# A change to a kernel

A Trainium2 kernel in Tile. Each change is traced through the code before it is run; then its result is given, and at the end why.

## The reference

~~~python
import numpy as np
import jax
import jax.numpy as jnp
def _softmax(x, axis=-1):
    return jax.nn.softmax(x, axis=axis)
def _gelu(x):
    return jax.nn.gelu(x, approximate=True)
def _silu(x):
    return jax.nn.silu(x)
def _sigmoid(x):
    return jax.nn.sigmoid(x)
def _layernorm(x, axis=-1, eps=1e-05):
    m = jnp.mean(x, axis=axis, keepdims=True)
    v = jnp.var(x, axis=axis, keepdims=True)
    return (x - m) / jnp.sqrt(v + eps)
def _scatter_add(tgt, idx, src, axis=0):
    return tgt.at[idx].add(src)
def _segment_sum(src, seg, n):
    return jax.ops.segment_sum(src, seg, n)
kernel_name = 'mk_cond_resid_d1_seqx_r2_4806c4'
def setup_inputs(seed: int=0):
    np.random.seed(seed)
    _w = jnp.asarray
    def _rec_inputs():
        import jax
        import jax.numpy as jnp
        _rk = jax.random.key(seed)
        x = 0.000341 + 1 * jax.random.normal(jax.random.fold_in(_rk, 1), (4, 1024, 512), jnp.float32)
        _lenS = 1024 - jax.random.randint(jax.random.fold_in(_rk, 7), (4,), 0, max(1, 1024 // 4) + 1, jnp.int32)
        _lenS2 = 1024 - jax.random.randint(jax.random.fold_in(_rk, 8), (4,), 0, max(1, 1024 // 4) + 1, jnp.int32)
        cond_512 = -0.003599 + 1.01223 * jax.random.normal(jax.random.fold_in(_rk, 11), (4, 256), jnp.float32)
        return (x, cond_512)
    x, cond_512 = _rec_inputs()
    def _L0_cond_setup():
        import jax, jax.numpy as jnp
        import numpy as np
        B, L, D = (8, 1024, 512)
        key = jax.random.key(seed)
        k0, k1, k2, k3 = jax.random.split(key, 4)
        hidden0 = jax.random.normal(k0, (B, D // 2), dtype=jnp.float32)
        hidden1 = jax.random.normal(k1, (B, D // 2), dtype=jnp.float32)
        x = jax.random.normal(k2, (B, L, D), dtype=jnp.float32)
        W = jax.random.normal(k3, (3 * D, D), dtype=jnp.float32) * (1.0 / np.sqrt(3 * D))
        b = jnp.zeros((D,), dtype=jnp.float32)
        return {'hidden0': hidden0, 'hidden1': hidden1, 'x': x, 'W': W, 'b': b}
    _L0_cond_all = _L0_cond_setup()
    _L0_cond_in = {k: v for k, v in _L0_cond_all.items() if k in ('W', 'b')}
    del _L0_cond_all
    return {'x': x, 'cond_512': cond_512, 'L0_cond_W': _L0_cond_in['W'], 'L0_cond_b': _L0_cond_in['b']}
def reference(x, cond_512, L0_cond_W, L0_cond_b):
    import jax
    import jax.numpy as jnp
    def _L0_cond_ref(hidden0, hidden1, x, W, b):
        import jax, jax.numpy as jnp
        import numpy as np
        B, L, D = (8, 1024, 512)
        hidden = jnp.concatenate([hidden0, hidden1], axis=-1)
        x_mean = jnp.mean(x, axis=1, keepdims=True)
        ones_L = jnp.ones((1, L, 1), dtype=x.dtype)
        fused = jnp.concatenate([x, x_mean * ones_L, hidden[:, None, :] * ones_L], axis=-1)
        relation = jax.nn.relu(jnp.einsum('bld,do->blo', fused, W) + b)
        return relation
    x = x + _L0_cond_ref(cond_512, cond_512, x, L0_cond_W, L0_cond_b)
    return x
_drawn_inputs = setup_inputs
def setup_inputs(seed=0):
    import zlib
    import numpy as np
    out = dict(_drawn_inputs(seed))
    spreads = {'L0_cond_b': (0.0, 0.1)}
    factors = {}
    for name, (base, spread) in spreads.items():
        noise = np.random.default_rng([zlib.crc32(name.encode()), seed]).standard_normal(out[name].shape)
        drawn = base * np.exp(spread * noise) if base else spread * noise
        out[name] = jnp.asarray(drawn.astype(out[name].dtype))
    for name, factor in factors.items():
        out[name] = (out[name] * factor).astype(out[name].dtype)
    return out
~~~

## The kernel

This version passes the check below.

~~~python
from contextlib import ExitStack
import concourse.bass as bass
import concourse.tile as tile
from concourse import mybir
from concourse._compat import with_exitstack
from concourse.masks import make_identity
F32 = mybir.dt.float32
F32R = mybir.dt.float32r
BF16 = mybir.dt.bfloat16
AF = mybir.ActivationFunctionType
ALU = mybir.AluOpType
AX = mybir.AxisListType
PSUM = bass.MemoryType.PSUM
WAYS = "KKKKKKKKKKKKBBBBBBIIIIIIIIIIIIII"
ORDER = """
X0.1 X0.0 fill relu W1.0 fill W1.1 fill W0.1 fill W0.0 fill W2.1 fill y1.1@d y1.0@p W2.0 fill X0.2 y0.2@d y0.0@p
y0.1@a T1.0 T1.1 C T0.1 T0.2 h1.1 T0.3 wh1@d Z3.1 T1.2 h0.1 T0.0 T1.3 l1.1@d h1.0 p0.1.0 Z3.0 wl1@p l0.1@d wh0r@a
p1.1.0 l1.0@d Z3.3 p0.1.1 wh0l@d h0.2 p1.1.1 h0.0 l0.2@d Z3.2 p1.0.1 h0.3 l0.0@d p1.0.0 h1.2 wl0r@p p0.0.0 wh3@d
h1.3 p0.1.2 wh2@a p1.1.2 l1.2@d V wl0l@d p0.0.1 p0.3.0 wl3@d Z4.3 p1.3.0 p1.0.2 y3.0@p y2.0@a p0.0.2 l1.3@d p0.2.0
Z4.2 l0.3@d p1.2.1 wl2@d p1.3.1 p0.2.1 p1.2.0 T2.0 B T2.1 T2.2 Z4.1 h2.0 T2.3 p0.3.1 l2.0@d h2.2 p0.3.2 p0.2.2 t3
Z4.0 h2.1 p3.0 h2.3 l2.1@d t1 p2.0 l2.2@d l2.3@d p2.1 T3.1 p3.2 T3.2 p2.3 h3.1 T3.3 p1.3.2 l3.1@p p3.3 T3.0 h3.3 M1
p2.2 K0@d M0 h3.0 p1.2.2 l3.3@d h3.2 p4.1 Z5.2 K1@a l3.0@d p5.1 to0 K2@a l3.2@d p5.3 Z5.0 ac1@p ac0@d p6.0 t2 t0
Z5.3 p7.3 g0.1 p6.1 g0.0 Z5.1 p5.0 d0.0 p5.2 T4.1 p7.0 T4.0 d0.1 g1.0 T4.3 p3.1 K5@a Z6.0 T4.2 p6.2 d1.0 as0 p6.3
h4.1 m0.0 Z6.2 h4.3 p4.3 l4.1@p m0.1 g1.1 p7.2 m0.2 Z6.3 K3@a l4.3@p p4.2 m0.3 g2.0 p10.1 Z6.1 h4.0 d2.0 p8.1 f0
l4.0@d K6@a Z7.0 p7.1 fa0 d1.1 p4.0 vh0 Z7.2 h4.2 p8.3 vl0 g2.1 p8.0 T5.3 K4@a d2.1 l4.2@d p11.0 T5.2 pb0 p11.3
bc0@a T5.1 h5.3 p11.2 b1@p T5.0 as1 p8.2 Z8.1 h5.1 p9.2 Z7.3 l5.3@p h5.0 l5.1@d Z7.1 p10.2 Z8.0 h5.2 l5.0@d p9.0
K7@a l5.2@d to1 Z8.3 K8@a p9.1 b2@p T6.3 r1@a p9.3 T6.1 Z8.2 p12.3 b0@p T6.0 K9@a h6.3 p10.0 T6.2 h6.1 p12.2 m1.0
l6.3@p Z9.1 h6.0 m1.1 p13.3 X1.0 h6.2 Z9.2 b5@p m1.2 p11.1 r0@a m1.3 p10.3 X3.1 K11@a F0@p l6.2@d p13.0 f1 l6.0@d
K10@a X1.1 p12.1 Z9.3 g3.0 l6.1@p T7.0 p16.2 fa1 Z9.0 p14.0 b6@p T7.3 vh1 p14.3 T7.1 h7.3 p15.1 vl1 h7.0 p12.0 T7.2
h7.1 p16.3 l7.3@d h7.2 l7.1@p pb1 T8.3 p14.2 bc1@a to2 as2 p15.3 K12 b4@p p15.2 m2.0 p16.1 m2.1 F1@p r4@a p13.2 m2.2
r2@a p17.1 m2.3 F2@p S1 X4.1 T8.1 p14.1 f2 p13.1 fa2 h8.1 F4@p S2 X5.0 p16.0 vh2 K13 S0 r5@a p17.3 S4 vl2 X5.1 F5@p
p17.0 l7.2@d K14 pb2 p17.2 bc2@a l8.1@p T8.2 S5 P18 p15.0 X2.0 l7.0@d X3.0 P19 p18.2 d3.0 K16 X4.0 h8.2 p19.0 T9.1
X2.1 g3.1 p19.1 b3@p T8.0 r12@a K17 p18.1 P21 h8.0 d3.1 p19.3 h8.3 l8.0@d X7.0 p19.2 h9.1 l8.2@d l8.3@p p18.0 P22
T9.2 p18.3 r3@a T9.0 h9.2 p21.3 F3@p T9.3 h9.0 p21.2 F19 h9.3 p22.3 K15 S19 as3 to3 S3 p22.1 F18 r16@a l9.1@p p22.2
m3.0 P20 r6@a m3.1 p22.0 F16@p P23 m3.2 p20.0 m3.3 p21.0 b10@p b7@d p20.2 f3 X6.1 fa3 p20.3 b9@p F22 p23.3 vh3 r15@a
l9.3@p vl3 p20.1 S22 r14@a p23.2 p21.1 pb3 F21 p23.0 bc3@a F14@d P24 p23.1 P27 p24.0 F23 r13@a p24.1 F20 P26 S23
p27.2 X6.0 P28 l9.2@d S20 r7@a p27.1 S16 r17@a F7@d S21 p26.1 P25 F6@d p24.2 r9@a l9.0@d S6 p27.3 F9@p b8@d p26.3
F15@d F12@p p27.0 p25.1 F27 b11@p p26.0 S27 p24.3 S14 S7 p28.1 S18 F24 S9 p25.3 r8@d P29 F13@d F8@p p28.3 P31r r10@a
F17@d S13 p26.2 r11@a S12 p25.2 X7.1 F26 F11@p S24 p31.0r F10@d S15 p28.0 S26 p31.1r S17 p28.2 p25.0 F28 p29.3 F25
S28 p29.0 S10 P30 S25 p29.1 P31l S11 p31.2r p31.3r p30.3 F31r S31r p30.0 S8 p29.2 p30.1 F29 p30.2 S29 p31.0l F30
p31.2l p31.3l S30 p31.1l F31l S31l
""".split()
@with_exitstack
def kernel_body(
    ctx: ExitStack,
    tc: tile.TileContext,
    x: bass.AP,
    cond: bass.AP,
    W: bass.AP,
    b: bass.AP,
    out: bass.AP,
):
    nc = tc.nc
    B, L, D = x.shape
    H = cond.shape[1]
    P, Q, NQ = 128, 32, 4
    J = D // P
    KH = H // P
    NK = L // P
    NT = B * NK
    LAST = NT - 1
    HALF = D // 2
    S_BUFS, O_BANKS, Z_BUFS, X_SLOTS, PARKS = 14, 5, 3, 6, 12
    E = 2
    UNITS = [(0, 1), (1, 1), (2, 2)] + [(t, 4) for t in range(4, NT, 4)]
    BY_PE = (0, 1, 2)
    Y_PARTS = {0: [(0, 1), (1, 1), (2, 2)], 1: [(0, 2), (2, 2)]}
    W_PARTS = [(0, 1), (1, 1), (2, 2)]
    X_SLOT = [2, 3, 4, 5, 0, 1, 2, 3]
    X_PARTS = {0: [(0, 1), (1, 1), (2, 2)]}
    W_SLOT, COND_SLOT = 0, 1
    big = ctx.enter_context(tc.tile_pool(name="big", bufs=1))
    banks = ctx.enter_context(tc.tile_pool(name="banks", bufs=1, space=PSUM))
    ctx.enter_context(tc.manual_schedule())
    def sb(name, shape, dtype=F32):
        return big.tile(shape, dtype, name=name)
    xs = [sb(f"x{i}", [P, 4, D]) for i in range(X_SLOTS)]
    zs = [sb(f"z{i}", [P, 4 * NQ, P]) for i in range(Z_BUFS)]
    w_hi = sb("w_hi", [P, J, D], F32R)
    w_lo = sb("w_lo", [P, J, D], F32R)
    w_mean = sb("w_mean", [P, J, D])
    his = [sb(f"hi{i}", [P, D], F32R) for i in range(S_BUFS)]
    los = [sb(f"lo{i}", [P, D], F32R) for i in range(S_BUFS)]
    parks = [sb(f"o{i}", [P, D]) for i in range(PARKS)]
    biases = [sb(f"bias{r}", [P, D]) for r in range(B)]
    wc = sb("wc", [P, KH, D])
    turned = [sb(f"xT{i}", [P, D]) for i in range(2)]
    terms = [sb(f"term{i}", [P, D]) for i in range(2)]
    conds = [sb(f"cond{i}", [P, D]) for i in range(2)]
    fold = sb("fold", [P // 2, D])
    v_acc = sb("v_acc", [P, D], F32R)
    b_sb = sb("b_sb", [P, D])
    c_sb = biases[B - 1][:Q, :H]
    ones = sb("ones", [P, P], F32R)
    warm = sb("warm", [P, P], BF16)
    cT = sb("cT", [P, KH, Q])
    sums = sb("sums", [P, B, J, 4])
    tot = sb("tot", [P, B, J])
    pre = sb("pre", [P, J, 2])
    one = sb("one", [P, 1])
    ident = terms[1][:, :P]
    ps_o = [banks.tile([P, D], F32, name=f"po{i}") for i in range(O_BANKS)]
    ps_x = [banks.tile([P, D], F32, name=f"px{i}") for i in range(2)]
    acc = banks.tile([P, D], F32, name="acc")
    nc_of = {"d": nc.vector, "a": nc.scalar, "p": nc.gpsimd}
    xv = x.rearrange("r (k p) d -> r p k d", p=P)
    ov = out.rearrange("r (k p) d -> r p k d", p=P)
    zv = x.rearrange("r (n t) (i d) -> r i t n d", t=Q, i=NQ)
    Wv = W.rearrange("(s a j e) o -> s j a e o", s=3, j=J, e=E)
    nc.vector.memset(warm, 0.0)
    nc.vector.memset(one, 1.0)
    nc.vector.memset(c_sb, 0.0)
    nc.vector.memset(sums, 0.0)
    make_identity(nc, ident)
    nc.gpsimd.memset(b_sb, 0.0)
    nc.gpsimd.memset(ones.bitcast(F32), 1.0)
    def fill():
        nc.tensor.matmul(
            acc, lhsT=warm, rhs=warm.rearrange("p (o d) -> p o d", o=1).to_broadcast([P, 4, P]),
            start=True, stop=True,
        )
    tasks = {}
    def task(name):
        def put(f):
            assert name not in tasks, name
            tasks[name] = f
        return put
    def dma(e, **kw):
        (nc.scalar if e == "a" else nc.sync).dma_start(**kw)
    def x_tile(t):
        return xs[X_SLOT[t // 4]][:, t % 4, :]
    unit_of = [u for u, (_, n) in enumerate(UNITS) for _ in range(n)]
    row_units = [[u for u, (t, _) in enumerate(UNITS) if t // NK == r] for r in range(B)]
    place, used = {}, 0
    for u, (t0, n) in enumerate(UNITS):
        for j in range(J):
            place[u, j] = (used + j * n // 4) % S_BUFS, j * n % 4 * P
        used += n
    def z_of(u):
        return (u - len(BY_PE)) % Z_BUFS
    @task("relu")
    def _(e):
        nc.scalar.activation(one, one, AF.Relu)
    for u, (t0, n) in enumerate(UNITS):
        r, k0 = divmod(t0, NK)
        if u in BY_PE:
            continue
        z = zs[z_of(u)]
        for i in range(NQ):
            @task(f"Z{u}.{i}")
            def _(e, z=z, r=r, i=i, k0=k0, n=n):
                dma(e, out=z[i * Q : (i + 1) * Q, : n * NQ], in_=zv[r, i, :, k0 * NQ : (k0 + n) * NQ, :])
    for i in range(E):
        for part, (j0, n) in enumerate(W_PARTS):
            @task(f"W{part}.{i}")
            def _(e, i=i, j0=j0, n=n):
                dma(e, out=xs[W_SLOT][i::E, j0 : j0 + n], in_=Wv[0, j0 : j0 + n, :, i].rearrange("j a o -> a j o"))
        @task(f"M{i}")
        def _(e, i=i):
            dma(e, out=w_mean[i::E], in_=Wv[1, :, :, i].rearrange("j a o -> a j o"))
    @task("V")
    def _(e):
        dma(
            e, out=xs[COND_SLOT].rearrange("p (s k) o -> p s k o", s=2),
            in_=W[2 * D : 3 * D].rearrange("(s p k) o -> p s k o", p=P, k=KH),
        )
    @task("C")
    def _(e):
        dma(e, out=c_sb[:B], in_=cond)
    @task("B")
    def _(e):
        dma(e, out=b_sb[0:1, :], in_=b.rearrange("(o d) -> o d", o=1))
    for g in range(NT // 4):
        for h, (i, n) in enumerate(X_PARTS.get(g, [(0, 2), (2, 2)])):
            @task(f"X{g}.{h}")
            def _(e, g=g, i=i, n=n):
                r, k = divmod(4 * g + i, NK)
                dma(e, out=xs[X_SLOT[g]][:, i : i + n], in_=xv[r, :, k : k + n, :])
    for j in range(J):
        for h, d in (("", slice(0, D)), ("l", slice(0, HALF)), ("r", slice(HALF, D))):
            @task(f"wh{j}{h}")
            def _(e, j=j, d=d):
                src, dst = xs[W_SLOT][:, j, d], w_hi[:, j, d]
                if e == "a":
                    nc.scalar.activation(dst, src, AF.Copy)
                else:
                    nc_of[e].tensor_copy(dst, src)
            @task(f"wl{j}{h}")
            def _(e, j=j, d=d):
                nc_of[e].tensor_tensor(w_lo[:, j, d], xs[W_SLOT][:, j, d], w_hi[:, j, d].bitcast(F32), ALU.subtract)
    def gathered(t):
        return parks[PARKS - 1 - t]
    for t in range(sum(UNITS[u][1] for u in BY_PE)):
        for h, (j0, n) in enumerate(Y_PARTS.get(t, [(0, J)])):
            @task(f"y{t}.{h}")
            def _(e, t=t, j0=j0, n=n):
                dst = gathered(t).rearrange("p (j a e) -> p j a e", j=J, e=E)[:, j0 : j0 + n]
                src = x_tile(t).rearrange("p (a j e) -> p j a e", j=J, e=E)[:, j0 : j0 + n]
                if e == "a":
                    nc.scalar.activation(dst, src, AF.Copy)
                else:
                    nc_of[e].tensor_copy(dst, src)
    for u, (t0, n) in enumerate(UNITS):
        r = t0 // NK
        s = row_units[r].index(u)
        for j in range(J):
            buf, col = place[u, j]
            m = n * P
            if u == 0:
                xT = ((ps_x[0], ps_x[1], ps_o[4], ps_o[4])[j])[:, j % 2 * m : (j % 2 + 1) * m]
            elif u == 1:
                xT = (acc, ps_o[3])[j // 2][:, j % 2 * m : (j % 2 + 1) * m]
            elif u == 2:
                xT = ps_x[j // 2][:, j % 2 * m : (j % 2 + 1) * m]
            else:
                xT = (turned if j % 2 else ps_x)[j // 2]
            @task(f"T{u}.{j}")
            def _(e, u=u, j=j, t0=t0, n=n, xT=xT):
                if u in BY_PE:
                    for i in range(n):
                        v = gathered(t0 + i)[:, j * P : (j + 1) * P]
                        nc.tensor.transpose(xT[:, i * P : (i + 1) * P], v, ident)
                    return
                nc.vector.transpose(
                    xT.rearrange("p (n t) -> p n t", t=Q),
                    zs[z_of(u)][:, : n * NQ].rearrange("p n (a j e) -> p n j a e", j=J, e=E)[:, :, j],
                )
            @task(f"h{u}.{j}")
            def _(e, r=r, j=j, s=s, xT=xT, buf=buf, col=col, m=m):
                nc.scalar.activation(
                    his[buf][:, col : col + m], xT, AF.Copy, accum_out=sums[:, r, j, s : s + 1]
                )
            @task(f"l{u}.{j}")
            def _(e, xT=xT, buf=buf, col=col, m=m):
                nc_of[e].tensor_tensor(
                    los[buf][:, col : col + m], xT, his[buf][:, col : col + m].bitcast(F32), ALU.subtract
                )
    for q in range(NQ):
        @task(f"t{q}")
        def _(e, q=q):
            nc.vector.transpose(
                cT[q * Q : (q + 1) * Q],
                c_sb.rearrange("r (q a k) -> r q k a", q=NQ, k=KH)[:, q],
            )
    for k in range(KH):
        @task(f"ac{k}")
        def _(e, k=k):
            nc_of[e].tensor_tensor(wc[:, k], xs[COND_SLOT][:, k], xs[COND_SLOT][:, KH + k], ALU.add)
    for r in range(B):
        for k in range(KH):
            @task(f"g{r}.{k}")
            def _(e, r=r, k=k):
                nc.scalar.activation(terms[k], wc[:, k], AF.Copy, scale=cT[:, k, r : r + 1])
            @task(f"d{r}.{k}")
            def _(e, r=r, k=k):
                nc.gpsimd.tensor_tensor(conds[r % 2], conds[r % 2] if k else b_sb, terms[k], ALU.add)
        @task(f"to{r}")
        def _(e, r=r, n=len(row_units[r])):
            add, v = nc.gpsimd.tensor_tensor, sums[:, r]
            if n == 4:
                add(pre, v[:, :, :2], v[:, :, 2:], ALU.add)
                v = pre
            add(tot[:, r], v[:, :, 0], v[:, :, 1], ALU.add)
            nc.gpsimd.tensor_scalar(tot[:, r], tot[:, r], 1.0 / L, None, ALU.mult)
        @task(f"as{r}")
        def _(e, r=r):
            nc.scalar.activation(acc, conds[r % 2], AF.Copy)
        for j in range(J):
            @task(f"m{r}.{j}")
            def _(e, r=r, j=j):
                nc.vector.scalar_tensor_tensor(
                    acc, w_mean[:, j, :], tot[:, r, j : j + 1], acc, ALU.mult, ALU.add
                )
        low, high = slice(0, P // 2), slice(P // 2, P)
        @task(f"f{r}")
        def _(e, low=low, high=high):
            nc.scalar.activation(fold, acc[high], AF.Copy)
        @task(f"fa{r}")
        def _(e, low=low):
            nc.vector.tensor_tensor(acc[low], acc[low], fold, ALU.add)
        @task(f"vh{r}")
        def _(e, low=low):
            nc.scalar.activation(v_acc[low], acc[low], AF.Copy)
        @task(f"vl{r}")
        def _(e, low=low, high=high):
            nc.vector.tensor_tensor(v_acc[high], acc[low], v_acc[low].bitcast(F32), ALU.subtract)
        @task(f"pb{r}")
        def _(e):
            nc.tensor.matmul(acc, lhsT=ones, rhs=v_acc, start=True, stop=True)
        @task(f"bc{r}")
        def _(e, r=r):
            nc.scalar.activation(biases[r], acc, AF.Copy)
    done = []
    def bank(t, h=0):
        return ps_o[(t + h) % O_BANKS]
    def product(t, j, n, h=None):
        u = unit_of[t]
        buf, col = place[u, j]
        a = (his, los, his)[n][buf]
        col += (t - UNITS[u][0]) * P
        m = (w_hi, w_hi, w_lo)[n][:, j]
        v = bank(t, h or 0)
        if h is not None:
            m, v = m[:, h * HALF : (h + 1) * HALF], v[:, :HALF]
        key = (t, h)
        nc.tensor.matmul(
            v, lhsT=a[:, col : col + P], rhs=m, start=WAYS[t] != "I" and key not in done,
            stop=done.count(key) == 3 * J - 1, skip_group_check=True,
        )
        done.append(key)
    for t in range(NT):
        for j in range(J):
            for n in range(3):
                @task(f"p{t}.{j}.{n}")
                def _(e, t=t, j=j, n=n):
                    product(t, j, n)
            @task(f"p{t}.{j}")
            def _(e, t=t, j=j):
                for n in range(3):
                    product(t, j, n)
            for h in range(2):
                @task(f"p{t}.{j}{'lr'[h]}")
                def _(e, t=t, j=j, h=h):
                    for n in range(3):
                        product(t, j, n, h)
    park_of = {t: i % PARKS for i, t in enumerate(t for t in range(NT) if WAYS[t] != "I")}
    for t in range(NT):
        r, k = divmod(t, NK)
        if t == LAST:
            for h in range(2):
                d = slice(h * HALF, (h + 1) * HALF)
                @task(f"P{t}{'lr'[h]}")
                def _(e, t=t, r=r, h=h, d=d):
                    nc.scalar.activation(bank(t, h)[:, :HALF], biases[r][:, d], AF.Copy)
                @task(f"F{t}{'lr'[h]}")
                def _(e, t=t, h=h, d=d):
                    nc.vector.scalar_tensor_tensor(
                        x_tile(t)[:, d], bank(t, h)[:, :HALF], 0.0, x_tile(t)[:, d], ALU.max, ALU.add
                    )
                @task(f"S{t}{'lr'[h]}")
                def _(e, t=t, r=r, k=k, d=d):
                    dma(e, out=ov[r, :, k, d], in_=x_tile(t)[:, d])
            continue
        @task(f"S{t}")
        def _(e, t=t, r=r, k=k):
            dma(e, out=ov[r, :, k, :], in_=x_tile(t))
        if WAYS[t] == "I":
            @task(f"P{t}")
            def _(e, t=t, r=r):
                nc.scalar.activation(bank(t), biases[r], AF.Copy)
            @task(f"F{t}")
            def _(e, t=t):
                nc.vector.scalar_tensor_tensor(x_tile(t), bank(t), 0.0, x_tile(t), ALU.max, ALU.add)
            continue
        o = parks[park_of[t]]
        if WAYS[t] == "K":
            @task(f"K{t}")
            def _(e, t=t, o=o):
                if e == "d":
                    nc.vector.tensor_copy(o, bank(t))
                else:
                    nc.scalar.activation(o, bank(t), AF.Copy)
            @task(f"b{t}")
            def _(e, o=o, r=r):
                nc_of[e].tensor_tensor(o, o, biases[r], ALU.add)
        else:
            @task(f"K{t}")
            def _(e, t=t, o=o, r=r):
                nc.vector.tensor_tensor(o, bank(t), biases[r], ALU.add)
        @task(f"r{t}")
        def _(e, o=o):
            if e == "d":
                nc.vector.tensor_scalar(o, o, 0.0, None, ALU.max)
            else:
                nc.scalar.activation(o, o, AF.Relu)
        @task(f"F{t}")
        def _(e, t=t, o=o):
            if e == "g":
                nc.vector.scalar_tensor_tensor(x_tile(t), o, 0.0, x_tile(t), ALU.max, ALU.add)
            else:
                nc_of[e].tensor_tensor(x_tile(t), o, x_tile(t), ALU.add)
    for name in ORDER:
        if name == "fill":
            fill()
            continue
        name, _, engine = name.partition("@")
        tasks.pop(name)(engine)
_INS = ["x", "cond_512", "L0_cond_W", "L0_cond_b"]
_OUTS = [((4, 1024, 512), "float32")]
def kernel(**inputs):
    import numpy as _np
    import concourse.bacc as _bacc
    import concourse.tile as _tile
    from concourse import mybir as _mybir
    from concourse.bass_utils import run_bass_kernel_spmd as _run
    nc = _bacc.Bacc("TRN2", target_bir_lowering=False, num_devices=1)
    arrays, args = {}, []
    for name in _INS:
        a = _np.ascontiguousarray(inputs[name])
        arrays[f"in_{name}_dram"] = a
        args.append(nc.dram_tensor(f"in_{name}_dram", a.shape, _mybir.dt.from_np(a.dtype), kind="ExternalInput").ap())
    for i, (shape, dtype) in enumerate(_OUTS):
        dt = _mybir.dt.from_np(_np.dtype(dtype))
        args.append(nc.dram_tensor(f"out_{i}_dram", shape, dt, kind="ExternalOutput").ap())
    with _tile.TileContext(nc) as tc:
        kernel_body(tc, *args)
    r = _run(nc, [arrays], core_ids=[0])
    return r.results[0]["out_0_dram"]
~~~

## The check

Each version is built for the chip and then run in the instruction-level simulator with its race detector on. The run must end, and the outputs must be finite and agree with the reference within bounds. A version can fail by a data race, a semaphore race, a deadlock, NaN or inf, wrong values, a read of memory that it has not written, or a refusal by the build. The simulator fills memory that was never written with NaN and refuses most reads of bytes that still belong to an earlier tile. Tile gives a tile its slot at its first write; tiles of one tag take their slots in the order in which the code first writes them, while other ready work may be reordered; a deadlock over slots is found when the kernel is built.

## Change 1, to the kernel above

~~~diff
--- before.py
+++ after.py
@@ -13,32 +13,32 @@
 PSUM = bass.MemoryType.PSUM
 WAYS = "KKKKKKKKKKKKBBBBBBIIIIIIIIIIIIII"
 ORDER = """
-X0.1 X0.0 fill relu W1.0 fill W1.1 fill W0.1 fill W0.0 fill W2.1 fill y1.1@d y1.0@p W2.0 fill X0.2 y0.2@d y0.0@p
-y0.1@a T1.0 T1.1 C T0.1 T0.2 h1.1 T0.3 wh1@d Z3.1 T1.2 h0.1 T0.0 T1.3 l1.1@d h1.0 p0.1.0 Z3.0 wl1@p l0.1@d wh0r@a
-p1.1.0 l1.0@d Z3.3 p0.1.1 wh0l@d h0.2 p1.1.1 h0.0 l0.2@d Z3.2 p1.0.1 h0.3 l0.0@d p1.0.0 h1.2 wl0r@p p0.0.0 wh3@d
-h1.3 p0.1.2 wh2@a p1.1.2 l1.2@d V wl0l@d p0.0.1 p0.3.0 wl3@d Z4.3 p1.3.0 p1.0.2 y3.0@p y2.0@a p0.0.2 l1.3@d p0.2.0
-Z4.2 l0.3@d p1.2.1 wl2@d p1.3.1 p0.2.1 p1.2.0 T2.0 B T2.1 T2.2 Z4.1 h2.0 T2.3 p0.3.1 l2.0@d h2.2 p0.3.2 p0.2.2 t3
-Z4.0 h2.1 p3.0 h2.3 l2.1@d t1 p2.0 l2.2@d l2.3@d p2.1 T3.1 p3.2 T3.2 p2.3 h3.1 T3.3 p1.3.2 l3.1@p p3.3 T3.0 h3.3 M1
-p2.2 K0@d M0 h3.0 p1.2.2 l3.3@d h3.2 p4.1 Z5.2 K1@a l3.0@d p5.1 to0 K2@a l3.2@d p5.3 Z5.0 ac1@p ac0@d p6.0 t2 t0
-Z5.3 p7.3 g0.1 p6.1 g0.0 Z5.1 p5.0 d0.0 p5.2 T4.1 p7.0 T4.0 d0.1 g1.0 T4.3 p3.1 K5@a Z6.0 T4.2 p6.2 d1.0 as0 p6.3
-h4.1 m0.0 Z6.2 h4.3 p4.3 l4.1@p m0.1 g1.1 p7.2 m0.2 Z6.3 K3@a l4.3@p p4.2 m0.3 g2.0 p10.1 Z6.1 h4.0 d2.0 p8.1 f0
-l4.0@d K6@a Z7.0 p7.1 fa0 d1.1 p4.0 vh0 Z7.2 h4.2 p8.3 vl0 g2.1 p8.0 T5.3 K4@a d2.1 l4.2@d p11.0 T5.2 pb0 p11.3
-bc0@a T5.1 h5.3 p11.2 b1@p T5.0 as1 p8.2 Z8.1 h5.1 p9.2 Z7.3 l5.3@p h5.0 l5.1@d Z7.1 p10.2 Z8.0 h5.2 l5.0@d p9.0
-K7@a l5.2@d to1 Z8.3 K8@a p9.1 b2@p T6.3 r1@a p9.3 T6.1 Z8.2 p12.3 b0@p T6.0 K9@a h6.3 p10.0 T6.2 h6.1 p12.2 m1.0
-l6.3@p Z9.1 h6.0 m1.1 p13.3 X1.0 h6.2 Z9.2 b5@p m1.2 p11.1 r0@a m1.3 p10.3 X3.1 K11@a F0@p l6.2@d p13.0 f1 l6.0@d
-K10@a X1.1 p12.1 Z9.3 g3.0 l6.1@p T7.0 p16.2 fa1 Z9.0 p14.0 b6@p T7.3 vh1 p14.3 T7.1 h7.3 p15.1 vl1 h7.0 p12.0 T7.2
-h7.1 p16.3 l7.3@d h7.2 l7.1@p pb1 T8.3 p14.2 bc1@a to2 as2 p15.3 K12 b4@p p15.2 m2.0 p16.1 m2.1 F1@p r4@a p13.2 m2.2
-r2@a p17.1 m2.3 F2@p S1 X4.1 T8.1 p14.1 f2 p13.1 fa2 h8.1 F4@p S2 X5.0 p16.0 vh2 K13 S0 r5@a p17.3 S4 vl2 X5.1 F5@p
-p17.0 l7.2@d K14 pb2 p17.2 bc2@a l8.1@p T8.2 S5 P18 p15.0 X2.0 l7.0@d X3.0 P19 p18.2 d3.0 K16 X4.0 h8.2 p19.0 T9.1
-X2.1 g3.1 p19.1 b3@p T8.0 r12@a K17 p18.1 P21 h8.0 d3.1 p19.3 h8.3 l8.0@d X7.0 p19.2 h9.1 l8.2@d l8.3@p p18.0 P22
-T9.2 p18.3 r3@a T9.0 h9.2 p21.3 F3@p T9.3 h9.0 p21.2 F19 h9.3 p22.3 K15 S19 as3 to3 S3 p22.1 F18 r16@a l9.1@p p22.2
-m3.0 P20 r6@a m3.1 p22.0 F16@p P23 m3.2 p20.0 m3.3 p21.0 b10@p b7@d p20.2 f3 X6.1 fa3 p20.3 b9@p F22 p23.3 vh3 r15@a
-l9.3@p vl3 p20.1 S22 r14@a p23.2 p21.1 pb3 F21 p23.0 bc3@a F14@d P24 p23.1 P27 p24.0 F23 r13@a p24.1 F20 P26 S23
-p27.2 X6.0 P28 l9.2@d S20 r7@a p27.1 S16 r17@a F7@d S21 p26.1 P25 F6@d p24.2 r9@a l9.0@d S6 p27.3 F9@p b8@d p26.3
-F15@d F12@p p27.0 p25.1 F27 b11@p p26.0 S27 p24.3 S14 S7 p28.1 S18 F24 S9 p25.3 r8@d P29 F13@d F8@p p28.3 P31r r10@a
-F17@d S13 p26.2 r11@a S12 p25.2 X7.1 F26 F11@p S24 p31.0r F10@d S15 p28.0 S26 p31.1r S17 p28.2 p25.0 F28 p29.3 F25
-S28 p29.0 S10 P30 S25 p29.1 P31l S11 p31.2r p31.3r p30.3 F31r S31r p30.0 S8 p29.2 p30.1 F29 p30.2 S29 p31.0l F30
-p31.2l p31.3l S30 p31.1l F31l S31l
+W0@a fill W1@a X0.0 X0.1 W2 fill relu fill W3 fill X0.2 fill Z3.3 fill y0.0@a T0.0 fill y1.0@d y1.1@p h0.0 y0.2@d
+y0.1@p l0.0@d T0.2 T0.1 T1.0 T1.1 wh0r@a wh0l@d Z3.0 T1.2 T1.3 T0.3 h1.0 p0.0.1 h0.1 wh1@d C p1.0.0 h1.1 p0.0.0
+l0.1@d h0.3 Z3.2 p1.1.0 wl1@p l1.0@d h0.2 p0.1.1 wh2@d Z3.1 h1.3 p0.1.0 l0.3@d h1.2 p1.0.1 l0.2@d p0.2.0 wh3@a
+l1.1@d p1.2.0 wl2@d V p0.2.1 p0.3.0 wl3@p B p1.1.2 l1.2@d p0.3.1 Z4.2 y3.0@a y2.0@d p0.1.2 wl0r@d p1.2.2 p1.2.1
+wl0l@p l1.3@d p1.1.1 T2.2 Z4.3 T2.3 p0.2.2 h2.3 T2.0 T2.1 h2.2 l2.3@d p1.3.2 h2.1 p1.3.0 l2.2@d Z4.1 p3.3 h2.0 Z4.0
+l2.0@d p2.3 t0 l2.1@d p3.2 t3 p2.0 T3.3 p0.0.2 p0.3.2 T3.1 p3.0 h3.3 T3.0 K0@a p1.3.1 l3.3@p p2.1 t1 h3.0 T3.2 M2
+p2.2 l3.0@d M1 h3.2 ac0@p p3.1 M3 h3.1 p1.0.2 p5.3 M0 K2@a K1@d to0 p4.3 Z5.3 l3.1@d ac1@p p5.0 Z5.0 t2 p4.0 l3.2@d
+g0.0 p4.1 K3@d g0.1 Z5.2 d0.0 p6.3 p6.1 T4.3 Z5.1 d0.1 p4.2 T4.1 T4.0 p5.2 K4@a Z6.2 T4.2 as0 p7.1 g1.0 p5.1 Z6.0
+h4.0 d1.0 p7.2 h4.3 l4.0@d p6.2 Z6.3 h4.2 m0.0 l4.3@p p7.0 K5@a m0.1 h4.1 p9.0 Z6.1 m0.2 g1.1 l4.1@p p6.0 m0.3 g2.0
+Z7.2 p10.3 l4.2@d f0 d1.1 p7.3 fa0 Z7.1 p9.3 K7@a T5.2 d2.0 g2.1 p8.3 T5.0 Z7.0 vh0 p8.0 T5.1 d2.1 h5.0 p9.2 K6@d
+h5.2 Z7.3 p8.2 T5.3 h5.1 vl0 p9.1 g3.1 X4.0 l5.1@p l5.2@d X1.0 p10.0 h5.3 l5.0@d p10.1 Z8.0 l5.3@p T6.0 p11.3 T6.2
+Z8.1 to1 pb0 p8.1 T6.3 bc0@a T6.1 as1 p10.2 b0@p K9@a m1.0 p12.2 Z9.3 K8@a m1.1 p11.2 b1@p h6.0 m1.2 h6.3 p14.2 m1.3
+h6.2 b3@p p12.1 r0@a l6.2@d p11.1 r1@a l6.0@d l6.3@p p13.2 K10@a h6.1 p11.0 f1 l6.1@p p15.3 r3@a fa1 p15.2 K11@a
+T7.3 F1@p p15.1 vh1 T7.2 h7.3 p15.0 T7.0 F0@p h7.2 S1 p12.3 Z8.2 vl1 h7.0 p14.0 Z9.0 T7.1 F3@p Z8.3 p16.3 b2@d X5.0
+h7.1 X4.1 pb1 p16.0 Z9.1 bc1@a to2 as2 p13.3 l7.3@p S0 K15 Z9.2 g3.0 p16.1 m2.0 b4@p X3.0 p13.1 m2.1 p14.3 m2.2 X1.1
+b5@p r4@a p12.0 m2.3 p13.0 f2 X3.1 K12 l7.1@p r2@a p16.2 fa2 p14.1 K13 vh2 F4@p r5@a p17.3 vl2 p17.0 l7.0@d F2@p S4
+T8.0 X2.1 pb2 p17.2 bc2@a d3.0 S2 P18 p17.1 K16 X5.1 h8.0 p18.1 T8.3 d3.1 P21 p18.0 T8.1 X2.0 K14 p18.2 h8.1 l7.2@d
+p21.3 P19 X6.0 T8.2 h8.3 p21.1 l8.0@d as3 l8.3@p p19.0 S3 P20 T9.0 p19.1 h8.2 l8.1@p T9.3 p21.0 h9.0 l8.2@d h9.3
+p18.3 F5@p T9.2 p20.3 T9.1 h9.2 p19.3 F18 S5 h9.1 p21.2 K17 P23 to3 p19.2 P22 b7@p m3.0 p20.2 r17@a m3.1 r12@a p22.1
+b6@p m3.2 r16@a p23.3 m3.3 p22.3 l9.3@p F19 f3 p20.0 r7@a X7.0 fa3 p20.1 S19 r14@a X6.1 vh3 p23.0 F14@p vl3 p23.2
+l9.2@d p23.1 F12@p b9@d pb3 p22.0 bc3@a F7@p r13@d P24 p22.2 F23 p24.0 F22 p24.3 F20 S22 P27 p24.2 S7 P28 r9@d S18
+F21 p24.1 F9@p P25 S14 l9.0@d r6@a S20 p27.1 P26 F6@d F17@p p28.2 p27.3 b11@d b10@p S17 p26.3 S21 p26.0 l9.1@d S6
+F13@p r10@a S9 p27.2 F24 p26.1 F16@p r11@d S24 p27.0 b8@d S23 p26.2 S12 F11@p X7.1 p28.3 F26 p25.0 S11 F27 P31l S26
+P29 p25.1 S13 r15@a p25.2 P31r F15@p p29.2 p28.0 p25.3 p29.1 F25 p31.3r r8@d S25 P30 p29.3 F8@p S15 p31.2r S16
+p31.0r S27 p30.1 F10@p S8 p28.1 p31.1r p29.0 F31r S31r p30.0 F29 S10 p31.3l F28 S29 p30.3 S28 p30.2 p31.0l F30
+p31.2l p31.1l S30 F31l S31l
 """.split()
 @with_exitstack
 def kernel_body(
@@ -61,11 +61,10 @@
     LAST = NT - 1
     HALF = D // 2
     S_BUFS, O_BANKS, Z_BUFS, X_SLOTS, PARKS = 14, 5, 3, 6, 12
-    E = 2
+    E = 4
     UNITS = [(0, 1), (1, 1), (2, 2)] + [(t, 4) for t in range(4, NT, 4)]
     BY_PE = (0, 1, 2)
     Y_PARTS = {0: [(0, 1), (1, 1), (2, 2)], 1: [(0, 2), (2, 2)]}
-    W_PARTS = [(0, 1), (1, 1), (2, 2)]
     X_SLOT = [2, 3, 4, 5, 0, 1, 2, 3]
     X_PARTS = {0: [(0, 1), (1, 1), (2, 2)]}
     W_SLOT, COND_SLOT = 0, 1
@@ -106,7 +105,7 @@
     xv = x.rearrange("r (k p) d -> r p k d", p=P)
     ov = out.rearrange("r (k p) d -> r p k d", p=P)
     zv = x.rearrange("r (n t) (i d) -> r i t n d", t=Q, i=NQ)
-    Wv = W.rearrange("(s a j e) o -> s j a e o", s=3, j=J, e=E)
+    Wv = W.rearrange("(s q j e) o -> s j q e o", s=3, j=J, e=E)
     nc.vector.memset(warm, 0.0)
     nc.vector.memset(one, 1.0)
     nc.vector.memset(c_sb, 0.0)
@@ -150,14 +149,13 @@
             @task(f"Z{u}.{i}")
             def _(e, z=z, r=r, i=i, k0=k0, n=n):
                 dma(e, out=z[i * Q : (i + 1) * Q, : n * NQ], in_=zv[r, i, :, k0 * NQ : (k0 + n) * NQ, :])
-    for i in range(E):
-        for part, (j0, n) in enumerate(W_PARTS):
-            @task(f"W{part}.{i}")
-            def _(e, i=i, j0=j0, n=n):
-                dma(e, out=xs[W_SLOT][i::E, j0 : j0 + n], in_=Wv[0, j0 : j0 + n, :, i].rearrange("j a o -> a j o"))
-        @task(f"M{i}")
-        def _(e, i=i):
-            dma(e, out=w_mean[i::E], in_=Wv[1, :, :, i].rearrange("j a o -> a j o"))
+    for j in range(J):
+        @task(f"W{j}")
+        def _(e, j=j):
+            dma(e, out=xs[W_SLOT][:, j], in_=Wv[0, j])
+        @task(f"M{j}")
+        def _(e, j=j):
+            dma(e, out=w_mean[:, j], in_=Wv[1, j])
     @task("V")
     def _(e):
         dma(
@@ -222,8 +220,8 @@
                         nc.tensor.transpose(xT[:, i * P : (i + 1) * P], v, ident)
                     return
                 nc.vector.transpose(
-                    xT.rearrange("p (n t) -> p n t", t=Q),
-                    zs[z_of(u)][:, : n * NQ].rearrange("p n (a j e) -> p n j a e", j=J, e=E)[:, :, j],
+                    xT.rearrange("p (n q e) -> p n q e", q=Q // E, e=E),
+                    zs[z_of(u)][:, : n * NQ].rearrange("p n (q j e) -> p n j q e", j=J, e=E)[:, :, j],
                 )
             @task(f"h{u}.{j}")
             def _(e, r=r, j=j, s=s, xT=xT, buf=buf, col=col, m=m):
~~~

### Trace

**Step 1. Hunks in order.**
- `ORDER` is replaced whole. Every queue's issue order changes, and `W0..W3` and `M0..M3` replace `W{part}.{i}` and `M0`, `M1`.
- `E = 2` becomes `E = 4`, which touches `Wv`, the `y` gathers and the `T` views. `W_PARTS` goes.
- `Wv` becomes `"(s q j e) o -> s j q e o"`.
- `W{j}` and `M{j}` each load one j block onto all 128 partitions of `xs[0][:, j]` and `w_mean[:, j]`.
- The DVE transpose output becomes `[p, n, q, e]`, with `q=Q // E`.

No tile, pool or bank is added, so no space sum is needed.

**Step 2. Do weights and activations still agree on the contraction index?**
W has 1536 = 3·32·4·4 rows, so q=32. `Wv[0, j]` in order (q, e) puts row 16q+4j+e on partition 4q+e.
In the gather, `"p (a j e) -> p j a e"` has a=32. Column j·128+4a+e of a park holds feature 16a+4j+e, and the PE transpose moves it to partition 4a+e. These agree.
In the DVE path, z partition 32i+t holds columns 128i..128i+127, with inner q=8. The 32 elements 4q+e of block n go to partition 32i+4q+e, feature 128i+16q+4j+e. The global q is 8i+q, so the partition is 4·(8i+q)+e, which agrees at i=0 and at i=3 (partition 127, j=3, feature 511).
`w_mean` uses the same map, and `sums[:, r, j]` comes from the same xT partitions. The cond path (`V`, `cT`) does not use E.

**Step 3. Are the new operands legal?**
The transpose input is [128, 16, 8, 4] with steps 128, 16, 1 behind the partition; the output is contiguous with equal dims. The earlier pair was [p, n, 32] against [p, n, 16, 2], already unequal in rank. The new pair is equal, and the output stream order is unchanged. The PSUM output is fp32.
The `W{j}` DMA writes SBUF [128, 512] from DRAM [32, 4, 512]. Both name 65,536 elements in the same order. The SBUF side steps partitions through dim 0 only, which is the Trainium skill's DMA rule in "DMA: Bandwidth & Descriptors"; the split lies on the DRAM side. Whether the builder insists on equal rank is not in the printed lines. This stays a residual risk, not a finding.

**Step 4. Is anything read before its writer in the new order?**
`X0.0` precedes `y0.0@a`, and `y0.0` fills park 11's j=0 block before `T0.0`. `y0.2` (j 2, 3) precedes `T0.2` and `T0.3`; `y0.1` precedes `T0.1`; `y1.0` and `y1.1` precede `T1.*`. `W0@a` precedes `wh0r`, `wh0l`.
`p0.0.1` follows `l0.0` and both halves of wh0. `p1.1.2` follows `wl1@p`. `p3.3`, which takes all three products, follows `h2.3`, `l2.3`, `wl3`. `p0.0.2` follows `wl0r`, `wl0l`. `Z3.0..3` all precede `T3.3`; `Z9.3, 9.0, 9.1, 9.2` all precede `T9.0`.
All four `t` tasks precede `g0.0`. The four `M` tasks precede `m0.0`. Closed.

**Step 5. PSUM banks.**
The last `fill` comes before `T1.0`, which takes `acc`. `T1.2/1.3` use po3 and their readers, ending at `l1.3@d`, precede `p3.3`. T0.2/0.3 use po4 and `l0.2`, `l0.3` precede `p4.3`.
p0 has its twelve products by `p0.3.2`, then `K0@a`, then `p5.3`. Middle: p10 runs 3, 0, 1, 2, then `K10@a`, then `p15.3`. Late: `F26` and `F27` precede `P31l` (bank 1) and `P31r` (bank 2).
`I` tiles never set start. Does their seed survive? "PSUM — Partial Sum Buffer" says a matmul without first_mm adds where the bit is set. Each bank's preceding user wrote all 512 columns, as `p13.*` does before `P18`, so the bits are set; ScalarE leaves them alone. `P18` follows `K13` and precedes `p18.1`.
The acc chain per row is as, m0..m3, f, fa, vh, vl, pb, bc; `as1` follows `bc0@a`, `as3` follows `bc2@a`.

**Step 6. Does any reused SBUF buffer get overwritten early?**
his/los: unit 5 j=2 takes buffer 0, after p0 ends. `h6.2` takes buffer 4 after `p4.0, p5.0, p6.0, p7.0`. `h7.2` takes buffer 8 after `p11.0`. `h8.2` takes buffer 12 after `p12.0` and `p13.0`. `h9.2` takes buffer 2 after `p18.0`, `p19.0`; `h9.3` takes buffer 3 after `p19.1`.
Parks: `K12` (park 0) follows `F0@p`; `K14` (park 2) follows `F2@p`; `K17` (park 5) follows `F5@p`.
x slots: `X4.*` follows every `wl`; `X5.*` follows `ac0`, `ac1`; `X6.0` follows `S0`, `S1`; `X6.1` follows `S2`, `S3`; `X7.0` follows `S4`, `S5`; `X7.1` follows `S7`, `S6`.
z0: `Z6.2` follows `T3.2`, and `Z9.3` follows `T6.1`. `turned[1]`: `T4.3` follows `h3.3`, `l3.3@p`.
The identity lives in `terms[1][:, :P]`; `g0.1`, its first overwriter, follows all `T2.*`. `biases[3]` overlays `c_sb`; `bc3` follows `t2`.

**Step 7. Bias and mean timing, engines.**
`to0` follows `h3.1`, the last of row 0. `to1` follows `h5.3`; `to2` follows `h7.1`; `to3` follows `h9.1`. terms[0] alternates g0.0, d0.0, g1.0, d1.0, g2.0, d2.0, g3.0, d3.0. `d3.0` reuses conds[1] after `as1`.
`K15` and `K12` follow `bc1`; `P24` follows `bc3`.
GpSimd may not touch PSUM. The `l…@p` names are 3.3, 4.3, 4.1, 5.1, 5.3, 6.3, 6.1, 7.3, 7.1, 8.3, 9.3: odd j, unit 3 or later, hence `turned` in SBUF. The `b`, `F` and `y` tasks on p use SBUF only.

**Step 8. Queues and removed waits.**
`W0@a` and `W1@a` issue from ScalarE, the rest from sync. Tile derives semaphores from the access history, and each dependency points backwards in the one listed order, so no cycle forms. The removed stepped-partition loads took no hand-written wait with them.

**Step 9. Weighing.**
No fault follows from the printed lines. The riskiest new access is the `W{j}`/`M{j}` load with a rank-3 source and rank-2 destination, followed by the four-dimensional transpose output. Data order is settled by `"(s q j e) o -> s j q e o"` matching `"p n (q j e) -> p n j q e"`. The forecast is a pass, with a small chance of a build refusal on shapes.

Verdict before the run: it passes the check (chance of passing: 88 in 100).

### Result

The version passed the check. It also gave the right result on a Trainium2 chip.

## Why change 1 passed

A near version produced NaN or inf:

~~~text
output 0 (4, 1024, 512): relative error nan (under 2e-2 is asked for); farthest at (0, 0, 0): nan for -1.9231586456298828; 2097152 of 2097152 elements are not finite
~~~

From that version to this one:

~~~diff
--- before.py
+++ after.py
@@ -14,4 +14,30 @@
 WAYS = "KKKKKKKKKKKKBBBBBBIIIIIIIIIIIIII"
 ORDER = """
+W0@a fill W1@a X0.0 X0.1 W2 fill relu fill W3 fill X0.2 fill Z3.3 fill y0.0@a T0.0 fill y1.0@d y1.1@p h0.0 y0.2@d
+y0.1@p l0.0@d T0.2 T0.1 T1.0 T1.1 wh0r@a wh0l@d Z3.0 T1.2 T1.3 T0.3 h1.0 p0.0.1 h0.1 wh1@d C p1.0.0 h1.1 p0.0.0
+l0.1@d h0.3 Z3.2 p1.1.0 wl1@p l1.0@d h0.2 p0.1.1 wh2@d Z3.1 h1.3 p0.1.0 l0.3@d h1.2 p1.0.1 l0.2@d p0.2.0 wh3@a
+l1.1@d p1.2.0 wl2@d V p0.2.1 p0.3.0 wl3@p B p1.1.2 l1.2@d p0.3.1 Z4.2 y3.0@a y2.0@d p0.1.2 wl0r@d p1.2.2 p1.2.1
+wl0l@p l1.3@d p1.1.1 T2.2 Z4.3 T2.3 p0.2.2 h2.3 T2.0 T2.1 h2.2 l2.3@d p1.3.2 h2.1 p1.3.0 l2.2@d Z4.1 p3.3 h2.0 Z4.0
+l2.0@d p2.3 t0 l2.1@d p3.2 t3 p2.0 T3.3 p0.0.2 p0.3.2 T3.1 p3.0 h3.3 T3.0 K0@a p1.3.1 l3.3@p p2.1 t1 h3.0 T3.2 M2
+p2.2 l3.0@d M1 h3.2 ac0@p p3.1 M3 h3.1 p1.0.2 p5.3 M0 K2@a K1@d to0 p4.3 Z5.3 l3.1@d ac1@p p5.0 Z5.0 t2 p4.0 l3.2@d
+g0.0 p4.1 K3@d g0.1 Z5.2 d0.0 p6.3 p6.1 T4.3 Z5.1 d0.1 p4.2 T4.1 T4.0 p5.2 K4@a Z6.2 T4.2 as0 p7.1 g1.0 p5.1 Z6.0
+h4.0 d1.0 p7.2 h4.3 l4.0@d p6.2 Z6.3 h4.2 m0.0 l4.3@p p7.0 K5@a m0.1 h4.1 p9.0 Z6.1 m0.2 g1.1 l4.1@p p6.0 m0.3 g2.0
+Z7.2 p10.3 l4.2@d f0 d1.1 p7.3 fa0 Z7.1 p9.3 K7@a T5.2 d2.0 g2.1 p8.3 T5.0 Z7.0 vh0 p8.0 T5.1 d2.1 h5.0 p9.2 K6@d
+h5.2 Z7.3 p8.2 T5.3 h5.1 vl0 p9.1 g3.1 X4.0 l5.1@p l5.2@d X1.0 p10.0 h5.3 l5.0@d p10.1 Z8.0 l5.3@p T6.0 p11.3 T6.2
+Z8.1 to1 pb0 p8.1 T6.3 bc0@a T6.1 as1 p10.2 b0@p K9@a m1.0 p12.2 Z9.3 K8@a m1.1 p11.2 b1@p h6.0 m1.2 h6.3 p14.2 m1.3
+h6.2 b3@p p12.1 r0@a l6.2@d p11.1 r1@a l6.0@d l6.3@p p13.2 K10@a h6.1 p11.0 f1 l6.1@p p15.3 r3@a fa1 p15.2 K11@a
+T7.3 F1@p p15.1 vh1 T7.2 h7.3 p15.0 T7.0 F0@p h7.2 S1 p12.3 Z8.2 vl1 h7.0 p14.0 Z9.0 T7.1 F3@p Z8.3 p16.3 b2@d X5.0
+h7.1 X4.1 pb1 p16.0 Z9.1 bc1@a to2 as2 p13.3 l7.3@p S0 K15 Z9.2 g3.0 p16.1 m2.0 b4@p X3.0 p13.1 m2.1 p14.3 m2.2 X1.1
+b5@p r4@a p12.0 m2.3 p13.0 f2 X3.1 K12 l7.1@p r2@a p16.2 fa2 p14.1 K13 vh2 F4@p r5@a p17.3 vl2 p17.0 l7.0@d F2@p S4
+T8.0 X2.1 pb2 p17.2 bc2@a d3.0 S2 P18 p17.1 K16 X5.1 h8.0 p18.1 T8.3 d3.1 P21 p18.0 T8.1 X2.0 K14 p18.2 h8.1 l7.2@d
+p21.3 P19 X6.0 T8.2 h8.3 p21.1 l8.0@d as3 l8.3@p p19.0 S3 P20 T9.0 p19.1 h8.2 l8.1@p T9.3 p21.0 h9.0 l8.2@d h9.3
+p18.3 F5@p T9.2 p20.3 T9.1 h9.2 p19.3 F18 S5 h9.1 p21.2 K17 P23 to3 p19.2 P22 b7@p m3.0 p20.2 r17@a m3.1 r12@a p22.1
+b6@p m3.2 r16@a p23.3 m3.3 p22.3 l9.3@p F19 f3 p20.0 r7@a X7.0 fa3 p20.1 S19 r14@a X6.1 vh3 p23.0 F14@p vl3 p23.2
+l9.2@d p23.1 F12@p b9@d pb3 p22.0 bc3@a F7@p r13@d P24 p22.2 F23 p24.0 F22 p24.3 F20 S22 P27 p24.2 S7 P28 r9@d S18
+F21 p24.1 F9@p P25 S14 l9.0@d r6@a S20 p27.1 P26 F6@d F17@p p28.2 p27.3 b11@d b10@p S17 p26.3 S21 p26.0 l9.1@d S6
+F13@p r10@a S9 p27.2 F24 p26.1 F16@p r11@d S24 p27.0 b8@d S23 p26.2 S12 F11@p X7.1 p28.3 F26 p25.0 S11 F27 P31l S26
+P29 p25.1 S13 r15@a p25.2 P31r F15@p p29.2 p28.0 p25.3 p29.1 F25 p31.3r r8@d S25 P30 p29.3 F8@p S15 p31.2r S16
+p31.0r S27 p30.1 F10@p S8 p28.1 p31.1r p29.0 F31r S31r p30.0 F29 S10 p31.3l F28 S29 p30.3 S28 p30.2 p31.0l F30
+p31.2l p31.1l S30 F31l S31l
 """.split()
 @with_exitstack
~~~

The change could most easily have broken the contraction index, because `E = 4` regroups features in three places. They agree. `"(s q j e) o -> s j q e o"` puts weight row 16q+4j+e on partition 4q+e. The gather `"p (a j e) -> p j a e"` and the view `"p n (q j e) -> p n j q e"` put the same feature on the same partition.

The new `ORDER` is the other risk. It must issue every producer before its reader, and reuse each bank and buffer only after the last read.

The near version differs only in the body of that string, which is empty there. The `@task` decorators only store functions. `for name in ORDER:` with `tasks.pop(name)(engine)` is the one place that issues them. With an empty list only the setup memsets and the identity are emitted. No load, product or `S` store exists, so the output keeps its NaN fill. The message reports 2097152 of 2097152 elements not finite, which is 4·1024·512, the whole output. The rule comes from the code together with the stated NaN fill of unwritten memory.

The trace in hindsight. The forecast was right. Steps 2, 4, 5 and 6 decided it: the index map, producer order, bank turnover and buffer reuse, all of which recount correctly. Step 7 has one wrong list: "The `l…@p` names are 3.3, 4.3, 4.1, 5.1, 5.3, 6.3, 6.1, 7.3, 7.1, 8.3, 9.3" gives 11 names, but `ORDER` has 12, with `l8.1@p` missing. Its j is odd, so it reads `turned` in SBUF and the conclusion stands. Step 3 left open whether the builder takes a rank-3 source with a rank-2 destination; the pass settles that it builds. The chip's right result supports the order and layout for that run.

To carry over. When a kernel issues its work only from a list of task names, check that the new list is populated and names every load, product and store, then check each producer and each slot reuse against its order.
